# A change to a kernel

A Trainium2 kernel in raw Bass. Each change is traced through the code before it is run; then its result is given, and at the end why.

## The inputs

The reference program's inputs, by name, type and shape:

~~~text
x: float32 [8, 512, 512]
ctx_1024: float32 [8, 512, 512]
mask_BxSxS2_fk0: float32 [8, 512, 512]
L0_xattn_weights: float32 [512, 512]
L0_xattn_bias: float32 [512]
L0_ffn_weight_q: int8 [512, 512]
L0_ffn_weight_scale: float32 [512]
L0_ffn_bias: float32 [512]
~~~

## The kernel

This version passes the check below. Parts that the changes do not touch are left out, as marked.

~~~python
from contextlib import ExitStack
import concourse.bass as bass
from concourse import mybir
F32 = mybir.dt.float32
F32R = mybir.dt.float32r
BF16 = mybir.dt.bfloat16
I8 = mybir.dt.int8
I32 = mybir.dt.int32
ALU = mybir.AluOpType
ACT = mybir.ActivationFunctionType
AX_X = mybir.AxisListType.X
P = 128
D = 512
NT = D // P
BATCHES = 8
ROWS = 512
TILES = BATCHES * ROWS // P
PER_BATCH = ROWS // P
SCORE_DIV = 0.72
LN_EPS = 1e-5
QUANT_EPS = 1e-6
QMAX = 127.0
ROUND_MAGIC = 1.5 * 2.0 ** 23
BODY = 2 * PER_BATCH
PHASE = PER_BATCH
HEAD = -PER_BATCH
LOOP_FIRST = PER_BATCH
LOOPS = (TILES - 2 * PER_BATCH) // BODY
TAIL = LOOP_FIRST + LOOPS * BODY
TAIL_STEPS = PER_BATCH + 2
FILLS = 7
WARM_UPS = 7
LAST_WARM_UPS = 10
LAST = TILES - 1
HALF = D // 2
def exists(base, n):
    return not isinstance(base, int) or 0 <= base + n < TILES
def last_batch(base):
    return isinstance(base, int) and base == TAIL
def slot(n, ring):
    return (PHASE + n) % ring
def wait_count(eng, sem, base, n):
    if isinstance(base, int):
        if base + n > 0:
            eng.wait_ge(sem, base + n)
    else:
        assert LOOP_FIRST + n > 0
        eng.wait_ge(sem, base + n)
def wait_dma(eng, sems, base, n):
    ring = len(sems)
    uses = (PHASE + n) // ring + 1
    eng.wait_ge(sems[slot(n, ring)], base * (16 // ring) + (16 * uses - PHASE * (16 // ring)))
def run_steps(eng, step, tail_steps=TAIL_STEPS):
    for d in range(PER_BATCH, BODY):
        step(HEAD, d)
    with eng.Fori(0, LOOPS) as pair:
        base = eng.snap(pair * BODY + LOOP_FIRST)
        for d in range(BODY):
            step(base, d)
    for d in range(tail_steps):
        step(TAIL, d)
def xattn_ffn_kernel(nc, x, ctx_rows, mask, weights, attn_bias, weight_q, weight_scale, ffn_bias, out):
# ... lines 63 to 66 left out
    with ExitStack() as stack:
        def sb(name, shape, dt=F32):
            return stack.enter_context(nc.sbuf_tensor(name, shape, dt))
        def bank(name):
            return stack.enter_context(nc.psum_tensor(name, [P, D], F32))
        def sem(name):
            return stack.enter_context(nc.semaphore(name))
        def sems(name, n):
            return [sem(f"{name}{i}") for i in range(n)]
# ... lines 76 to 93 left out
        wq_t = sb("wq_t", [P, NT, D], BF16)
        wscale_wide = sb("wscale_wide", [P, D])
        ffn_bias_wide = sb("ffn_bias_wide", [P, D])
# ... lines 97 to 105 left out
        pt_lo = sb("pt_lo", [P, 2, NT, P], F32R)
        x1 = sb("x1", [P, 2, D])
        x1_plus = sb("x1_plus", [P, 2, D])
        x1_neg = sb("x1_neg", [P, 2, D])
        x1_round = sb("x1_round", [P, 2, D])
        x1_int = sb("x1_int", [P, 2, D], BF16)
        xq_t = sb("xq_t", [P, 2, NT, P], BF16)
        ffn_out = sb("ffn_out", [P, 2, D])
        out_tile = sb("out_tile", [P, 2, D])
        ct_hi = sb("ct_hi", [P, 2, NT, ROWS], F32R)
# ... lines 116 to 125 left out
        prob_sum = sb("prob_sum", [P, 4])
        inv_sum = sb("inv_sum", [P, 4])
        stats2 = sb("stats2", [P, 4, 6])
        meanvar2 = sb("meanvar2", [P, 4, 2])
        var_eps2 = sb("var_eps2", [P, 4])
        rstd2 = sb("rstd2", [P, 4])
        abs_max = sb("abs_max", [P, 4])
        q_range = sb("q_range", [P, 4])
        inv_range = sb("inv_range", [P, 4])
        x_scale = sb("x_scale", [P, 4])
        neg_gain = sb("neg_gain", [P, 4])
        last_stats2 = sb("last_stats2", [P, 2, 6])
        ps_scores = bank("ps_scores")
        ps_xt = bank("ps_xt")
        ps_ct = bank("ps_ct")
        ps_vw = bank("ps_vw")
        ps_pt = bank("ps_pt")
        ps_attn = bank("ps_attn")
        ps_ut = bank("ps_ut")
        ps_ffn = bank("ps_ffn")
        first_ct_banks = [ps_ct, ps_vw, ps_pt, ps_attn]
        first_vw_banks = [ps_vw, ps_attn, ps_ut, ps_ffn]
        last_attn_banks = [ps_attn, ps_vw]
        last_ffn_banks = [ps_ffn, ps_xt]
        x_loaded = sems("x_loaded", 8)
        ctx_loaded = sems("ctx_loaded", 4)
        mask_loaded = sems("mask_loaded", 4)
        out_stored = sems("out_stored", 2)
        last_stored = sem("last_stored")
        w_loaded = sems("w_loaded", NT)
        attn_bias_loaded = sem("attn_bias_loaded")
        wq_loaded = sem("wq_loaded")
        wscale_loaded = sem("wscale_loaded")
        ffn_bias_loaded = sem("ffn_bias_loaded")
        fills_done = sem("fills_done")
        ones_ready = sem("ones_ready")
# ... lines 162 to 209 left out
        q_range_ready = sem("q_range_ready")
        inv_range_ready = sem("inv_range_ready")
        x_scale_ready = sem("x_scale_ready")
        neg_gain_ready = sem("neg_gain_ready")
        x1_round_ready = sem("x1_round_ready")
        x1_int_ready = sem("x1_int_ready")
        xq_t_ready = sem("xq_t_ready")
        ffn_out_ready = sem("ffn_out_ready")
        out_ready = sem("out_ready")
        last_attn_done = sem("last_attn_done")
        last_ffn_done = sem("last_ffn_done")
        last_x1_ready = sem("last_x1_ready")
        last_stats2_ready = sem("last_stats2_ready")
        last_ffn_out_ready = sem("last_ffn_out_ready")
        last_out_ready = sem("last_out_ready")
        def col(tile, n):
            k = slot(n, 4)
            return tile[:, k:k + 1]
        def batch_of(n):
            return slot(n, BODY) // PER_BATCH
        def is_tile(base, n, tile):
            return isinstance(base, int) and base + n == tile
        def half_of(h):
            return slice(h * HALF, (h + 1) * HALF)
        def flat(ap):
            return ap.rearrange("p t d -> p (t d)")
        block = stack.enter_context(nc.Block())
        @block.sync
        def _(sp):
            def load_x(tile, k):
                sp.dma_start(x_in[:, k, :], x_rows[bass.ds(tile, P), :]).then_inc(x_loaded[k], 16)
            def load_ctx(tile, k):
                sp.dma_start(ctx_in[:, k, :], ctx_flat[bass.ds(tile, P), :]).then_inc(ctx_loaded[k], 16)
            def load_mask(tile, k):
                sp.dma_start(mask_in[:, k, :], mask_rows[bass.ds(tile, P), :]).then_inc(mask_loaded[k], 16)
# ... lines 245 to 253 left out
            load_x(2 * P, 2)
            with nc.allow_non_contiguous_dma(reason="512 bias values, one per partition and chunk"):
                sp.dma_start(attn_bias_col[:, :], attn_bias.rearrange("(t p) -> p t", p=P)) \
                    .then_inc(attn_bias_loaded, 16)
# ... lines 258 to 260 left out
            def load_ffn_constants():
                sp.dma_start(ffn_bias_wide[:, :], ffn_bias.rearrange("(a d) -> a d", a=1).to_broadcast([P, D])) \
                    .then_inc(ffn_bias_loaded, 16)
                sp.dma_start(wscale_wide[:, :], weight_scale.rearrange("(a d) -> a d", a=1).to_broadcast([P, D])) \
                    .then_inc(wscale_loaded, 16)
            def step(base, d, row):
# ... lines 267 to 281 left out
                if is_tile(base, n, LAST):
                    for h in range(2):
                        sp.wait_ge(last_out_ready, h + 1)
                        sp.dma_start(out_rows[LAST * P:TILES * P, half_of(h)], out_tile[:, slot(n, 2), half_of(h)]) \
                            .then_inc(last_stored, 16)
                elif exists(base, n):
                    wait_count(sp, out_ready, base, n + 1)
                    k = slot(n, 2)
                    sp.dma_start(out_rows[bass.ds(row + n * P, P), :], out_tile[:, k, :]) \
# ... lines 291 to 298 left out
            for d in range(TAIL_STEPS + 2):
                step(TAIL, d, TAIL * P)
            sp.wait_ge(out_stored[0], 16 * (TILES // 2))
            sp.wait_ge(out_stored[1], 16 * (TILES // 2 - 1))
            sp.wait_ge(last_stored, 2 * 16)
        @block.tensor
        def _(pe):
            def warm_up(bank_, products):
                for _ in range(products):
                    nc.tensor.matmul(bank_[:, 0:P], ones[:, :], ones[:, :], start=True, stop=True)
            def transpose4(bank_, src, done, eye=identity):
                for t in range(NT):
                    last = nc.tensor.transpose(bank_[:, t * P:(t + 1) * P], src[:, t * P:(t + 1) * P], eye[:, :])
                last.then_inc(done, 1)
            def product3(bank_, lhs_hi, lhs_lo, rhs_hi, rhs_lo, done, before=None):
                for t in range(NT):
                    if before:
                        before(t)
                    nc.tensor.matmul(bank_, lhs_hi(t), rhs_hi(t), start=(t == 0), stop=False)
                    nc.tensor.matmul(bank_, lhs_hi(t), rhs_lo(t), start=False, stop=False)
                    last = nc.tensor.matmul(bank_, lhs_lo(t), rhs_hi(t), start=False, stop=(t == NT - 1))
                last.then_inc(done, 1)
            def first_scores():
                pe.wait_ge(xt_hi_ready, 1)
# ... lines 323 to 329 left out
                for t in range(NT):
                    last = nc.tensor.matmul(ps_scores[:, :], xt_hi[:, 0, t, :], ct_lo[:, 0, t, :],
                                            start=False, stop=(t == NT - 1))
                last.then_inc(scores_done, 1)
            def ctx_times_w(base, n, bank_):
                j = slot(n, PER_BATCH)
                half = batch_of(n)
                product3(bank_[:, :], lambda t: ct_hi[:, half, t, j * P:(j + 1) * P],
                         lambda t: ct_lo[:, half, t, j * P:(j + 1) * P],
                         lambda t: w_hi[:, t, :], lambda t: w_lo[:, t, :], vw_done,
                         before=(lambda t: pe.wait_ge(w_lo_ready, t + 1)) if is_tile(base, n, 0) else None)
            def bias_times_w():
                pe.wait_ge(bias_lo_ready, 1)
                pe.wait_ge(vw_lo_ready, 2)
                product3(ps_attn[:, :], lambda t: attn_bias_hi[:, t, :], lambda t: attn_bias_lo[:, t, :],
                         lambda t: w_hi[:, t, :], lambda t: w_lo[:, t, :], bias_w_done)
            def turn_ffn_weights():
                pe.wait_ge(identity16_ready, 1)
                pe.wait_ge(wq_rows_ready, 1)
                for i in range(NT):
                    into = (ps_ut, ps_ffn)[i // 2][:, :].bitcast(BF16)
                    for o in range(NT):
                        at = (i % 2) * D + o * P
                        last = nc.tensor.transpose(into[:, at:at + P], wq_rows[:, o, i * P:(i + 1) * P],
                                                   identity16[:, :])
                    if i % 2:
                        last.then_inc(wq_t_done, 1)
            pe.wait_ge(ones_ready, 1)
            warm_up(ps_ffn, WARM_UPS)
            pe.wait_ge(identity_ready, 1)
            for t in range(PER_BATCH):
                if t == PER_BATCH - 1:
                    pe.wait_ge(x_norm_ready, 1)
                    transpose4(ps_xt, x_norm[:, 0, :], xt_done)
                pe.wait_ge(ctx_loaded[t], 16)
                transpose4(first_ct_banks[t], ctx_in[:, t, :], ct_done)
            def step(base, d):
                if is_tile(base, d, 0):
                    first_scores()
                    ctx_times_w(base, d, first_vw_banks[0])
                elif exists(base, d):
                    k = slot(d, 2)
                    half = batch_of(d)
# ... lines 373 to 375 left out
                    wait_count(pe, probs_ready, base, d)
                    product3(ps_scores[:, :], lambda t: xt_hi[:, k, t, :], lambda t: xt_lo[:, k, t, :],
                             lambda t: ct_hi[:, half, t, :], lambda t: ct_lo[:, half, t, :], scores_done)
                if exists(base, d + 1):
                    n = d + 1
                    wait_count(pe, x_norm_ready, base, n + 1)
                    wait_count(pe, xt_lo_ready, base, n)
                    transpose4(ps_xt, x_norm[:, slot(n, 2), :], xt_done)
                if exists(base, d + 4):
                    n = d + 4
                    wait_dma(pe, ctx_loaded, base, n)
                    wait_count(pe, ct_lo_ready, base, n)
                    transpose4(ps_ct, ctx_in[:, slot(n, 4), :], ct_done)
                if is_tile(base, d, 0):
                    ctx_times_w(base, d + 1, first_vw_banks[1])
                def turn_integers(n):
                    wait_count(pe, x1_int_ready, base, n + 1)
                    wait_count(pe, xq_t_ready, base, n)
                    if is_tile(base, n, 0):
                        pe.wait_ge(wq_t_ready, 2)
                    transpose4(ps_ut[:, :].bitcast(BF16), x1_int[:, slot(n, 2), :], ut_done, identity16)
                def attend(n):
                    k1 = slot(n, 2)
                    half1 = batch_of(n)
                    wait_count(pe, pt_lo_ready, base, n + 1)
                    if slot(n, PER_BATCH) == 0:
                        wait_count(pe, vw_lo_ready, base, n + PER_BATCH)
                    wait_count(pe, x1_ready, base, n)
                    if is_tile(base, n, 0):
                        pe.wait_ge(bias_w_ready, 1)
                    if is_tile(base, n, LAST):
                        for h in range(2):
                            product3(last_attn_banks[h][:, 0:HALF],
                                     lambda t: pt_hi[:, k1, t, :], lambda t: pt_lo[:, k1, t, :],
                                     lambda t: vw_hi[:, half1, t, half_of(h)],
                                     lambda t: vw_lo[:, half1, t, half_of(h)], last_attn_done)
                        return
                    product3(ps_attn[:, :], lambda t: pt_hi[:, k1, t, :], lambda t: pt_lo[:, k1, t, :],
                             lambda t: vw_hi[:, half1, t, :], lambda t: vw_lo[:, half1, t, :], attn_done)
                def feed_forward(n):
                    wait_count(pe, xq_t_ready, base, n + 1)
                    wait_count(pe, ffn_out_ready, base, n)
                    if is_tile(base, n, LAST):
                        for h in range(2):
                            for t in range(NT):
                                last = nc.tensor.matmul(last_ffn_banks[h][:, 0:HALF], xq_t[:, slot(n, 2), t, :],
                                                        wq_t[:, t, half_of(h)], start=(t == 0), stop=(t == NT - 1))
                            last.then_inc(last_ffn_done, 1)
                        return
                    for t in range(NT):
                        last = nc.tensor.matmul(ps_ffn[:, :], xq_t[:, slot(n, 2), t, :], wq_t[:, t, :],
                                                start=(t == 0), stop=(t == NT - 1))
                    last.then_inc(ffn_done, 1)
                def turn_probs(n):
                    wait_count(pe, probs_ready, base, n + 1)
                    wait_count(pe, pt_lo_ready, base, n)
                    transpose4(ps_pt, probs[:, slot(n, 2), :], pt_done)
                if last_batch(base):
                    if d > 0 and exists(base, d):
                        feed_forward(d - 3)
                    if exists(base, d - 1):
                        attend(d - 1)
                    if is_tile(base, d - 1, LAST):
                        feed_forward(d - 3)
                    if exists(base, d):
                        turn_probs(d)
                    if is_tile(base, d - 2, LAST):
                        warm_up(ps_scores, LAST_WARM_UPS)
                    turn_integers(d - 2)
                    if not exists(base, d):
                        feed_forward(d - 2)
                else:
                    if exists(base, d - 2):
                        turn_integers(d - 2)
                    if exists(base, d - 1):
                        attend(d - 1)
                    if exists(base, d - 2):
                        feed_forward(d - 2)
                    turn_probs(d)
                if is_tile(base, d, 0):
# ... lines 456 to 458 left out
                if exists(base, d + 4):
                    n = d + 4
                    wait_count(pe, ct_lo_ready, base, n + 1)
                    wait_count(pe, vw_lo_ready, base, n if not is_tile(base, n, PER_BATCH) else d + 1)
                    ctx_times_w(base, n, ps_vw)
                if is_tile(base, d, 1):
# ... lines 465 to 467 left out
        def _(act):
            def split_ctx(n, bank_):
                j = slot(n, PER_BATCH)
                nc.scalar.activation(ct_hi[:, batch_of(n), :, j * P:(j + 1) * P],
                                     bank_[:, :].rearrange("p (t k) -> p t k", t=NT),
                                     ACT.Copy).then_inc(ct_hi_ready, 1)
            def normalise(base, n):
                wait_count(act, shift1_ready, base, n + 1)
                wait_count(act, xt_done, base, n - 1)
                nc.scalar.activation(x_norm[:, slot(n, 2), :], x_in[:, slot(n, 8), :], ACT.Identity,
                                     bias=col(shift1, n), scale=col(rstd1, n)).then_inc(x_norm_ready, 1)
            def split_x(base, n):
                wait_count(act, xt_done, base, n + 1)
                nc.scalar.activation(flat(xt_hi[:, slot(n, 2), :, :]), ps_xt[:, :], ACT.Copy).then_inc(xt_hi_ready, 1)
            def split_vw(base, n, bank_):
                wait_count(act, vw_done, base, n + 1)
                nc.scalar.activation(vw_hi[:, batch_of(n), slot(n, PER_BATCH), :], bank_[:, :],
                                     ACT.Copy).then_inc(vw_hi_ready, 1)
# ... lines 486 to 496 left out
            def step(base, d):
                def clear_integers(n):
                    wait_count(act, ut_done, base, n + 1)
                    wait_count(act, ffn_done, base, n - 1)
                    nc.scalar.activation(flat(xq_t[:, slot(n, 2), :, :]), ps_ut[:, :].bitcast(BF16)[:, 0:D],
                                         ACT.Copy).then_inc(xq_t_ready, 1)
                def round_integers(n):
                    wait_count(act, neg_gain_ready, base, n + 1)
                    nc.scalar.activation(x1_round[:, slot(n, 2), :], x1_neg[:, slot(n, 2), :], ACT.Identity,
                                         bias=round_magic[:, 0:1], scale=col(neg_gain, n)).then_inc(x1_round_ready, 1)
                    wait_count(act, x1_round_ready, base, n + 1)
                    wait_count(act, ut_done, base, n - 1)
                    nc.scalar.activation(x1_int[:, slot(n, 2), :], x1_round[:, slot(n, 2), :], ACT.Copy,
                                         bias=-ROUND_MAGIC).then_inc(x1_int_ready, 1)
                if exists(base, d):
                    wait_count(act, neg_max_ready, base, d + 1)
# ... lines 513 to 538 left out
                if is_tile(base, d, 0):
                    for t in range(2, PER_BATCH):
                        split_vw(base, d + t, first_vw_banks[t])
                    act.wait_ge(bias_w_done, 1)
                    nc.scalar.activation(bias_w[:, :], ps_attn[:, :], ACT.Copy).then_inc(bias_w_ready, 1)
                if exists(base, d - 1) and not is_tile(base, d - 1, LAST):
                    n = d - 1
# ... lines 546 to 559 left out
        def _(dve):
            def lo_part(lo, whole, hi, ready):
                nc.vector.tensor_tensor(lo, whole, hi.bitcast(F32), ALU.subtract).then_inc(ready, 1)
            def split_x(base, n):
                wait_count(dve, xt_hi_ready, base, n + 1)
                lo_part(flat(xt_lo[:, slot(n, 2), :, :]), ps_xt[:, :], flat(xt_hi[:, slot(n, 2), :, :]), xt_lo_ready)
            def split_ctx(base, n, bank_):
                j = slot(n, PER_BATCH)
                wait_count(dve, ct_hi_ready, base, n + 1)
                lo_part(ct_lo[:, batch_of(n), :, j * P:(j + 1) * P], bank_[:, :].rearrange("p (t k) -> p t k", t=NT),
                        ct_hi[:, batch_of(n), :, j * P:(j + 1) * P], ct_lo_ready)
            def split_vw(base, n, bank_):
                j = slot(n, PER_BATCH)
                wait_count(dve, vw_hi_ready, base, n + 1)
                lo_part(vw_lo[:, batch_of(n), j, :], bank_[:, :], vw_hi[:, batch_of(n), j, :], vw_lo_ready)
            def x_statistics(base, n):
                wait_dma(dve, x_loaded, base, n)
                nc.vector.bn_stats(stats1[:, slot(n, 4), :], x_in[:, slot(n, 8), :]).then_inc(stats1_ready, 1)
                wait_count(dve, stats1_ready, base, n + 1)
            def x_mean_var(n):
                nc.vector.bn_aggr(meanvar1[:, slot(n, 4), :], stats1[:, slot(n, 4), :]).then_inc(meanvar1_ready, 1)
            x_statistics(HEAD, PER_BATCH)
            x_mean_var(PER_BATCH)
# ... lines 583 to 588 left out
            for i in range(NT):
                dve.wait_ge(w_hi_ready, i + 1)
                lo_part(w_lo[:, i, :], w_raw[:, i, :], w_hi[:, i, :], w_lo_ready)
            x_statistics(HEAD, PER_BATCH + 2)
            x_mean_var(PER_BATCH + 2)
            def step(base, d):
                def scale_ffn(n):
                    wait_count(dve, ffn_done, base, n + 1)
                    wait_count(dve, x_scale_ready, base, n + 1)
                    if is_tile(base, n, 0):
                        dve.wait_ge(wscale_loaded, 16)
                    wait_count(dve, out_ready, base, n - 1)
                    nc.vector.scalar_tensor_tensor(out=ffn_out[:, slot(n, 2), :], in0=ps_ffn[:, :],
                                                   scalar=col(x_scale, n), in1=wscale_wide[:, :], op0=ALU.mult,
                                                   op1=ALU.mult).then_inc(ffn_out_ready, 1)
                def split_probs(n):
                    wait_count(dve, pt_hi_ready, base, n + 1)
                    lo_part(flat(pt_lo[:, slot(n, 2), :, :]), ps_pt[:, :], flat(pt_hi[:, slot(n, 2), :, :]),
                            pt_lo_ready)
                def quantisation(n):
                    wait_count(dve, x1_neg_ready, base, n + 1)
                    nc.vector.tensor_reduce(col(abs_max, n), x1_neg[:, slot(n, 2), :], AX_X, ALU.max,
                                            apply_absolute_value=True).then_inc(abs_max_ready, 1)
                    wait_count(dve, abs_max_ready, base, n + 1)
                    wait_count(dve, rstd2_ready, base, n + 1)
                    nc.vector.tensor_scalar(col(q_range, n), col(abs_max, n), col(rstd2, n), QUANT_EPS,
                                            ALU.mult, ALU.max).then_inc(q_range_ready, 1)
                    wait_count(dve, q_range_ready, base, n + 1)
                    nc.vector.reciprocal(col(inv_range, n), col(q_range, n)).then_inc(inv_range_ready, 1)
                    nc.vector.tensor_scalar(col(x_scale, n), col(q_range, n), 1.0 / QMAX, None,
                                            ALU.mult).then_inc(x_scale_ready, 1)
                    wait_count(dve, inv_range_ready, base, n + 1)
                    nc.vector.tensor_scalar(col(neg_gain, n), col(inv_range, n), col(rstd2, n), -QMAX,
                                            ALU.mult, ALU.mult).then_inc(neg_gain_ready, 1)
                def residual_last():
                    n = LAST - TAIL
                    dve.wait_ge(x_plus_ready, TILES)
                    dve.wait_ge(inv_sum_ready, TILES)
                    dve.wait_ge(x1_plus_ready, TILES - 2)
                    for h in range(2):
                        dve.wait_ge(last_attn_done, h + 1)
                        nc.vector.scalar_tensor_tensor(out=x1[:, slot(n, 2), half_of(h)], in0=last_attn_banks[h][:, 0:HALF],
                                                       scalar=col(inv_sum, n), in1=x_plus[:, slot(n, 2), half_of(h)],
                                                       op0=ALU.mult, op1=ALU.add).then_inc(last_x1_ready, 1)
                        dve.wait_ge(last_x1_ready, h + 1)
                        nc.vector.bn_stats(last_stats2[:, h, :],
                                           x1[:, slot(n, 2), half_of(h)]).then_inc(last_stats2_ready, 1)
                    dve.wait_ge(last_stats2_ready, 2)
                    nc.vector.bn_aggr(meanvar2[:, slot(n, 4), :],
                                      last_stats2.rearrange("p h s -> p (h s)")).then_inc(meanvar2_ready, 1)
                    dve.wait_ge(meanvar2_ready, TILES)
                    nc.vector.tensor_scalar(x1_neg[:, slot(n, 2), :], x1[:, slot(n, 2), :],
                                            meanvar2[:, slot(n, 4), 0:1], -1.0,
                                            ALU.subtract, ALU.mult).then_inc(x1_neg_ready, 1)
                def round_last():
                    n = LAST - TAIL
                    dve.wait_ge(neg_gain_ready, TILES)
                    nc.vector.tensor_scalar(x1_round[:, slot(n, 2), :], x1_neg[:, slot(n, 2), :], col(neg_gain, n),
                                            ROUND_MAGIC, ALU.mult, ALU.add).then_inc(x1_round_ready, 1)
                    dve.wait_ge(x1_round_ready, TILES)
                    dve.wait_ge(ut_done, TILES - 2)
                    nc.vector.tensor_scalar(x1_int[:, slot(n, 2), :], x1_round[:, slot(n, 2), :], ROUND_MAGIC, None,
                                            ALU.subtract).then_inc(x1_int_ready, 1)
                def finish_last():
                    n = LAST - TAIL
                    dve.wait_ge(x1_plus_ready, TILES)
                    dve.wait_ge(out_ready, TILES - 2)
                    dve.wait_ge(out_stored[1], 16 * (TILES // 2 - 1))
                    for h in range(2):
                        dve.wait_ge(last_ffn_done, h + 1)
                        nc.vector.scalar_tensor_tensor(out=ffn_out[:, slot(n, 2), half_of(h)], in0=last_ffn_banks[h][:, 0:HALF],
                                                       scalar=col(x_scale, n), in1=wscale_wide[:, half_of(h)],
                                                       op0=ALU.mult, op1=ALU.mult).then_inc(last_ffn_out_ready, 1)
                        dve.wait_ge(last_ffn_out_ready, h + 1)
                        nc.vector.tensor_tensor(out_tile[:, slot(n, 2), half_of(h)], ffn_out[:, slot(n, 2), half_of(h)],
                                                x1_plus[:, slot(n, 2), half_of(h)], ALU.add).then_inc(last_out_ready, 1)
                if exists(base, d):
                    wait_count(dve, scores_done, base, d + 1)
                    nc.vector.tensor_reduce(col(neg_max, d), ps_scores[:, :], AX_X, ALU.max,
                                            negate=True).then_inc(neg_max_ready, 1)
                if last_batch(base) and d > 0:
                    quantisation(d - 2)
                if is_tile(base, d - 2, LAST):
                    round_last()
                if exists(base, d + 3):
                    x_statistics(base, d + 3)
                if exists(base, d):
                    wait_count(dve, exp_ready, base, d + 1)
                    wait_dma(dve, mask_loaded, base, d)
                    nc.vector.tensor_tensor(probs[:, slot(d, 2), :], ps_scores[:, :], mask_in[:, slot(d, 4), :],
                                            ALU.mult).then_inc(probs_ready, 1)
                if exists(base, d + 3):
                    x_mean_var(d + 3)
                if exists(base, d):
                    nc.vector.reciprocal(col(inv_sum, d), col(prob_sum, d)).then_inc(inv_sum_ready, 1)
                if exists(base, d + 1):
                    split_x(base, d + 1)
                if exists(base, d + 4):
                    split_ctx(base, d + 4, ps_ct)
                if is_tile(base, d, 0):
                    for t in range(2):
                        split_vw(base, d + t, first_vw_banks[t])
                    dve.wait_ge(ones_ready, 1)
                    dve.wait_ge(attn_bias_loaded, 16)
                    for t in range(NT):
                        nc.vector.tensor_scalar(attn_bias_wide[:, t, :], ones[:, :], attn_bias_col[:, t:t + 1], None,
                                                ALU.mult).then_inc(bias_wide_ready, 1)
                    dve.wait_ge(bias_hi_ready, 1)
                    lo_part(attn_bias_lo[:, :, :], attn_bias_wide[:, :, :], attn_bias_hi[:, :, :], bias_lo_ready)
                if last_batch(base) and d > 0 and exists(base, d):
                    scale_ffn(d - 3)
                if is_tile(base, d - 1, LAST):
                    residual_last()
                    scale_ffn(d - 3)
                elif exists(base, d - 1):
                    n = d - 1
                    wait_count(dve, attn_done, base, n + 1)
                    wait_count(dve, x_plus_ready, base, n + 1)
                    wait_count(dve, inv_sum_ready, base, n + 1)
                    wait_count(dve, x1_plus_ready, base, n - 1)
                    nc.vector.scalar_tensor_tensor(out=x1[:, slot(n, 2), :], in0=ps_attn[:, :], scalar=col(inv_sum, n),
                                                   in1=x_plus[:, slot(n, 2), :], op0=ALU.mult,
                                                   op1=ALU.add).then_inc(x1_ready, 1)
                    if is_tile(base, d, LAST):
                        split_probs(d)
                    wait_count(dve, x1_ready, base, n + 1)
                    nc.vector.bn_stats(stats2[:, slot(n, 4), :], x1[:, slot(n, 2), :]).then_inc(stats2_ready, 1)
                    wait_count(dve, stats2_ready, base, n + 1)
                if exists(base, d - 2) and not last_batch(base):
                    scale_ffn(d - 2)
                if exists(base, d - 1) and not is_tile(base, d - 1, LAST):
                    n = d - 1
                    nc.vector.bn_aggr(meanvar2[:, slot(n, 4), :], stats2[:, slot(n, 4), :]).then_inc(meanvar2_ready, 1)
                if exists(base, d) and not is_tile(base, d, LAST):
                    split_probs(d)
                if is_tile(base, d, 0):
                    for t in range(2, PER_BATCH):
                        split_vw(base, d + t, first_vw_banks[t])
                if exists(base, d - 1) and not last_batch(base):
                    quantisation(d - 1)
                if exists(base, d + 4):
                    split_vw(base, d + 4, ps_vw)
                if is_tile(base, d - 2, LAST):
                    finish_last()
                elif last_batch(base) and not exists(base, d):
                    scale_ffn(d - 2)
            run_steps(dve, step)
        @block.gpsimd
        def _(pool):
            nc.gpsimd.memset(ones[:, :], 1.0).then_inc(ones_ready, 1)
            nc.gpsimd.memset(identity[:, :], 0.0).then_inc(fills_done, 1)
            nc.gpsimd.memset(minus_half[:, :], -0.5).then_inc(fills_done, 1)
            nc.gpsimd.memset(round_magic[:, :], ROUND_MAGIC).then_inc(fills_done, 1)
            nc.gpsimd.memset(scale1[:, 0:1], -1.0).then_inc(fills_done, 1)
            nc.gpsimd.memset(scale1[:, 1:2], SCORE_DIV ** 2).then_inc(fills_done, 1)
            nc.gpsimd.memset(eps1[:, :], LN_EPS * SCORE_DIV ** 2).then_inc(fills_done, 1)
            nc.gpsimd.memset(eps2[:, :], LN_EPS).then_inc(fills_done, 1)
            pool.wait_ge(fills_done, FILLS)
            nc.gpsimd.affine_select(out=identity[:, :], in_=identity[:, :], compare_op=ALU.not_equal, fill=1.0,
                                    base=0, pattern=[[-1, P]], channel_multiplier=1).then_inc(identity_ready, 1)
            pool.wait_ge(identity_ready, 1)
            nc.gpsimd.tensor_copy(identity16[:, :], identity[:, :]).then_inc(identity16_ready, 1)
            def norm_factors(base, n):
                k = slot(n, 4)
                wait_count(pool, meanvar1_ready, base, n + 1)
                nc.gpsimd.tensor_tensor(scaled1[:, k, :], meanvar1[:, k, :], scale1[:, :],
                                        ALU.mult).then_inc(scaled1_ready, 1)
                wait_count(pool, scaled1_ready, base, n + 1)
                nc.gpsimd.tensor_tensor(col(var_eps1, n), scaled1[:, k, 1:2], eps1[:, :],
                                        ALU.add).then_inc(var_eps1_ready, 1)
                wait_count(pool, var_eps1_ready, base, n + 1)
                nc.gpsimd.tensor_tensor(col(rstd1, n), col(var_eps1, n), minus_half[:, :],
                                        ALU.pow).then_inc(rstd1_ready, 1)
                wait_count(pool, rstd1_ready, base, n + 1)
                nc.gpsimd.tensor_tensor(col(shift1, n), scaled1[:, k, 0:1], col(rstd1, n),
                                        ALU.mult).then_inc(shift1_ready, 1)
            for t in range(3):
                norm_factors(HEAD, PER_BATCH + t)
            pool.wait_ge(wq_loaded, 16)
            nc.gpsimd.tensor_copy(flat(wq_rows[:, :, :]), flat(wq_words[:, :, :]).bitcast(I8)) \
                .then_inc(wq_rows_ready, 1)
            def step(base, d):
                def add_up(n):
                    wait_count(pool, ffn_out_ready, base, n + 1)
                    wait_count(pool, x1_plus_ready, base, n + 1)
                    if not isinstance(base, int) or base + n >= 2:
                        wait_dma(pool, out_stored, base, n - 2)
                    nc.gpsimd.tensor_tensor(out_tile[:, slot(n, 2), :], ffn_out[:, slot(n, 2), :],
                                            x1_plus[:, slot(n, 2), :], ALU.add).then_inc(out_ready, 1)
                if exists(base, d + 3):
                    norm_factors(base, d + 3)
                if exists(base, d):
                    wait_dma(pool, x_loaded, base, d)
                    if is_tile(base, d, 0):
                        pool.wait_ge(bias_w_ready, 1)
                    wait_count(pool, x1_ready, base, d - 1)
                    nc.gpsimd.tensor_tensor(x_plus[:, slot(d, 2), :], x_in[:, slot(d, 8), :], bias_w[:, :],
                                            ALU.add).then_inc(x_plus_ready, 1)
                if last_batch(base) and d > 0 and exists(base, d):
                    add_up(d - 3)
                if exists(base, d - 1):
                    n = d - 1
                    wait_count(pool, meanvar2_ready, base, n + 1)
                    nc.gpsimd.tensor_tensor(col(var_eps2, n), meanvar2[:, slot(n, 4), 1:2], eps2[:, :],
                                            ALU.add).then_inc(var_eps2_ready, 1)
                    wait_count(pool, var_eps2_ready, base, n + 1)
                    nc.gpsimd.tensor_tensor(col(rstd2, n), col(var_eps2, n), minus_half[:, :],
                                            ALU.pow).then_inc(rstd2_ready, 1)
                    if is_tile(base, n, LAST):
                        add_up(n - 2)
                    if is_tile(base, n, 0):
                        pool.wait_ge(ffn_bias_loaded, 16)
                    if is_tile(base, n, LAST):
                        pool.wait_ge(last_x1_ready, 2)
                        pool.wait_ge(out_ready, TILES - 2)
                    else:
                        wait_count(pool, x1_ready, base, n + 1)
                    nc.gpsimd.tensor_tensor(x1_plus[:, slot(n, 2), :], x1[:, slot(n, 2), :], ffn_bias_wide[:, :],
                                            ALU.add).then_inc(x1_plus_ready, 1)
                if last_batch(base):
                    if not exists(base, d) and not is_tile(base, d - 2, LAST):
                        add_up(d - 2)
                elif exists(base, d - 2):
                    add_up(d - 2)
            run_steps(pool, step)
_INS = ['x', 'ctx_1024', 'mask_BxSxS2_fk0', 'L0_xattn_weights', 'L0_xattn_bias', 'L0_ffn_weight_q',
        'L0_ffn_weight_scale', 'L0_ffn_bias']
def kernel(**inputs):
    import numpy as _np
    import concourse.bacc as _bacc
    from concourse import mybir as _mybir
    from concourse.bass_utils import run_bass_kernel_spmd as _run
    nc = _bacc.Bacc("TRN2", target_bir_lowering=False, num_devices=1)
    arrays, args = {}, []
    for name in _INS:
# ... lines 824 to 827 left out
        args.append(nc.dram_tensor(f"in_{name}_dram", a.shape, _mybir.dt.from_np(a.dtype), kind="ExternalInput").ap())
    shape = arrays["in_x_dram"].shape
    args.append(nc.dram_tensor("out_0_dram", shape, _mybir.dt.from_np(_np.dtype("float32")),
                               kind="ExternalOutput").ap())
    xattn_ffn_kernel(nc, *args)
    r = _run(nc, [arrays], core_ids=[0])
    return r.results[0]["out_0_dram"]
~~~

## The check

Each version is built for the chip and then run in the instruction-level simulator with its race detector on. The run must end, and the outputs must be finite and agree with the reference within bounds. A version can fail by a data race, a semaphore race, a deadlock, NaN or inf, wrong values, a read of memory that it has not written, or a refusal by the build. The simulator fills memory that was never written with NaN and refuses most reads of bytes that still belong to an earlier tile.

## Change 1, to the kernel above

~~~diff
--- before.py
+++ after.py
@@ -135,6 +135,7 @@
         x_scale = sb("x_scale", [P, 4])
         neg_gain = sb("neg_gain", [P, 4])
         last_stats2 = sb("last_stats2", [P, 2, 6])
+        last_x1_plus = sb("last_x1_plus", [P, D])
         ps_scores = bank("ps_scores")
         ps_xt = bank("ps_xt")
         ps_ct = bank("ps_ct")
@@ -146,7 +147,7 @@
         first_ct_banks = [ps_ct, ps_vw, ps_pt, ps_attn]
         first_vw_banks = [ps_vw, ps_attn, ps_ut, ps_ffn]
         last_attn_banks = [ps_attn, ps_vw]
-        last_ffn_banks = [ps_ffn, ps_xt]
+        last_ffn_banks = [ps_ct, ps_xt]
         x_loaded = sems("x_loaded", 8)
         ctx_loaded = sems("ctx_loaded", 4)
         mask_loaded = sems("mask_loaded", 4)
@@ -219,6 +220,8 @@
         last_attn_done = sem("last_attn_done")
         last_ffn_done = sem("last_ffn_done")
         last_x1_ready = sem("last_x1_ready")
+        last_x1_round_ready = sem("last_x1_round_ready")
+        last_x1_int_ready = sem("last_x1_int_ready")
         last_stats2_ready = sem("last_stats2_ready")
         last_ffn_out_ready = sem("last_ffn_out_ready")
         last_out_ready = sem("last_out_ready")
@@ -229,6 +232,8 @@
             return slot(n, BODY) // PER_BATCH
         def is_tile(base, n, tile):
             return isinstance(base, int) and base + n == tile
+        def ffn_bank(base, n):
+            return ps_scores if is_tile(base, n, LAST - 1) else ps_ffn
         def half_of(h):
             return slice(h * HALF, (h + 1) * HALF)
         def flat(ap):
@@ -389,7 +394,10 @@
                 if is_tile(base, d, 0):
                     ctx_times_w(base, d + 1, first_vw_banks[1])
                 def turn_integers(n):
-                    wait_count(pe, x1_int_ready, base, n + 1)
+                    if is_tile(base, n, LAST):
+                        pe.wait_ge(last_x1_int_ready, 1)
+                    else:
+                        wait_count(pe, x1_int_ready, base, n + 1)
                     wait_count(pe, xq_t_ready, base, n)
                     if is_tile(base, n, 0):
                         pe.wait_ge(wq_t_ready, 2)
@@ -414,7 +422,6 @@
                              lambda t: vw_hi[:, half1, t, :], lambda t: vw_lo[:, half1, t, :], attn_done)
                 def feed_forward(n):
                     wait_count(pe, xq_t_ready, base, n + 1)
-                    wait_count(pe, ffn_out_ready, base, n)
                     if is_tile(base, n, LAST):
                         for h in range(2):
                             for t in range(NT):
@@ -422,8 +429,10 @@
                                                         wq_t[:, t, half_of(h)], start=(t == 0), stop=(t == NT - 1))
                             last.then_inc(last_ffn_done, 1)
                         return
+                    if not is_tile(base, n, LAST - 1):
+                        wait_count(pe, ffn_out_ready, base, n)
                     for t in range(NT):
-                        last = nc.tensor.matmul(ps_ffn[:, :], xq_t[:, slot(n, 2), t, :], wq_t[:, t, :],
+                        last = nc.tensor.matmul(ffn_bank(base, n)[:, :], xq_t[:, slot(n, 2), t, :], wq_t[:, t, :],
                                                 start=(t == 0), stop=(t == NT - 1))
                     last.then_inc(ffn_done, 1)
                 def turn_probs(n):
@@ -440,7 +449,7 @@
                     if exists(base, d):
                         turn_probs(d)
                     if is_tile(base, d - 2, LAST):
-                        warm_up(ps_scores, LAST_WARM_UPS)
+                        warm_up(ps_attn, LAST_WARM_UPS)
                     turn_integers(d - 2)
                     if not exists(base, d):
                         feed_forward(d - 2)
@@ -598,7 +607,7 @@
                     if is_tile(base, n, 0):
                         dve.wait_ge(wscale_loaded, 16)
                     wait_count(dve, out_ready, base, n - 1)
-                    nc.vector.scalar_tensor_tensor(out=ffn_out[:, slot(n, 2), :], in0=ps_ffn[:, :],
+                    nc.vector.scalar_tensor_tensor(out=ffn_out[:, slot(n, 2), :], in0=ffn_bank(base, n)[:, :],
                                                    scalar=col(x_scale, n), in1=wscale_wide[:, :], op0=ALU.mult,
                                                    op1=ALU.mult).then_inc(ffn_out_ready, 1)
                 def split_probs(n):
@@ -644,11 +653,11 @@
                     n = LAST - TAIL
                     dve.wait_ge(neg_gain_ready, TILES)
                     nc.vector.tensor_scalar(x1_round[:, slot(n, 2), :], x1_neg[:, slot(n, 2), :], col(neg_gain, n),
-                                            ROUND_MAGIC, ALU.mult, ALU.add).then_inc(x1_round_ready, 1)
-                    dve.wait_ge(x1_round_ready, TILES)
+                                            ROUND_MAGIC, ALU.mult, ALU.add).then_inc(last_x1_round_ready, 1)
+                    dve.wait_ge(last_x1_round_ready, 1)
                     dve.wait_ge(ut_done, TILES - 2)
                     nc.vector.tensor_scalar(x1_int[:, slot(n, 2), :], x1_round[:, slot(n, 2), :], ROUND_MAGIC, None,
-                                            ALU.subtract).then_inc(x1_int_ready, 1)
+                                            ALU.subtract).then_inc(last_x1_int_ready, 1)
                 def finish_last():
                     n = LAST - TAIL
                     dve.wait_ge(x1_plus_ready, TILES)
@@ -661,7 +670,7 @@
                                                        op0=ALU.mult, op1=ALU.mult).then_inc(last_ffn_out_ready, 1)
                         dve.wait_ge(last_ffn_out_ready, h + 1)
                         nc.vector.tensor_tensor(out_tile[:, slot(n, 2), half_of(h)], ffn_out[:, slot(n, 2), half_of(h)],
-                                                x1_plus[:, slot(n, 2), half_of(h)], ALU.add).then_inc(last_out_ready, 1)
+                                                last_x1_plus[:, half_of(h)], ALU.add).then_inc(last_out_ready, 1)
                 if exists(base, d):
                     wait_count(dve, scores_done, base, d + 1)
                     nc.vector.tensor_reduce(col(neg_max, d), ps_scores[:, :], AX_X, ALU.max,
@@ -670,6 +679,8 @@
                     quantisation(d - 2)
                 if is_tile(base, d - 2, LAST):
                     round_last()
+                    scale_ffn(d - 4)
+                    scale_ffn(d - 3)
                 if exists(base, d + 3):
                     x_statistics(base, d + 3)
                 if exists(base, d):
@@ -699,7 +710,6 @@
                     scale_ffn(d - 3)
                 if is_tile(base, d - 1, LAST):
                     residual_last()
-                    scale_ffn(d - 3)
                 elif exists(base, d - 1):
                     n = d - 1
                     wait_count(dve, attn_done, base, n + 1)
@@ -730,8 +740,6 @@
                     split_vw(base, d + 4, ps_vw)
                 if is_tile(base, d - 2, LAST):
                     finish_last()
-                elif last_batch(base) and not exists(base, d):
-                    scale_ffn(d - 2)
             run_steps(dve, step)
         @block.gpsimd
         def _(pool):
@@ -794,20 +802,20 @@
                     wait_count(pool, var_eps2_ready, base, n + 1)
                     nc.gpsimd.tensor_tensor(col(rstd2, n), col(var_eps2, n), minus_half[:, :],
                                             ALU.pow).then_inc(rstd2_ready, 1)
-                    if is_tile(base, n, LAST):
-                        add_up(n - 2)
                     if is_tile(base, n, 0):
                         pool.wait_ge(ffn_bias_loaded, 16)
+                    into = x1_plus[:, slot(n, 2), :]
                     if is_tile(base, n, LAST):
+                        into = last_x1_plus[:, :]
                         pool.wait_ge(last_x1_ready, 2)
-                        pool.wait_ge(out_ready, TILES - 2)
                     else:
                         wait_count(pool, x1_ready, base, n + 1)
-                    nc.gpsimd.tensor_tensor(x1_plus[:, slot(n, 2), :], x1[:, slot(n, 2), :], ffn_bias_wide[:, :],
+                    nc.gpsimd.tensor_tensor(into, x1[:, slot(n, 2), :], ffn_bias_wide[:, :],
                                             ALU.add).then_inc(x1_plus_ready, 1)
                 if last_batch(base):
-                    if not exists(base, d) and not is_tile(base, d - 2, LAST):
-                        add_up(d - 2)
+                    if is_tile(base, d - 2, LAST):
+                        add_up(d - 4)
+                        add_up(d - 3)
                 elif exists(base, d - 2):
                     add_up(d - 2)
             run_steps(pool, step)
~~~

### Trace

1. The diff in order:
   - SBUF `last_x1_plus` [P, D] is added (2 KiB per partition), and `last_ffn_banks` becomes `[ps_ct, ps_xt]`.
   - Semaphores `last_x1_round_ready` and `last_x1_int_ready` are added.
   - `ffn_bank` gives `ps_scores` for tile 30, otherwise `ps_ffn`.
   - PE `turn_integers(LAST)` waits on the new semaphore.
   - `feed_forward` drops the `ffn_out_ready` wait for tiles 30 and 31, and tile 30 writes `ps_scores`.
   - The last warm-up writes `ps_attn` instead of `ps_scores`.
   - `scale_ffn` reads `ffn_bank`.
   - `round_last` increments the new semaphores, and `finish_last` reads `last_x1_plus`.
   - DVE's `scale_ffn` of tiles 29 and 30 moves behind `round_last`.
   - Pool's `x1_plus` for tile 31 goes to `last_x1_plus` without the `out_ready` wait, and `add_up` of 29 and 30 moves to d=5.

2. Numbers: TILES=32, LOOPS=3, TAIL=28, LAST=31, tail d=0..5. PE in the tail:
   - d=3: ff(28), attend(30), turn_probs(31), turn_integers(29).
   - d=4: attend(31), ff(29), turn_integers(30), ff(30).
   - d=5: warm_up, turn_integers(31), ff(31).

   No tile is lost or doubled on PE.

3. Is `ps_scores` free when ff(30) writes it? Its last users are tile 31's exp and the `probs` multiply. `turn_probs(31)` on PE waits `probs_ready` >= 32, and DVE waits `exp_ready` before that multiply. That wait precedes ff(30) on PE, so the bank is free. DVE reads it after `ffn_done` >= 31, and no later score product exists. Closed.

4. Are `ps_ct` and `ps_xt` free for ff(31)?
   - `ps_ct` last held tile 31's context, at base 20, d=7. There PE waits `ct_lo_ready` >= 32 before `ctx_times_w`.
   - `ps_xt` was last read by `split_x(31)` on DVE at d=2. PE's d=3 wait on `probs_ready` >= 32 comes from a later DVE instruction, and the Trainium skill's SBUF/PSUM material describes VectorE's queue as strict FIFO (the PSUM page). The ACT read precedes it through `xt_hi_ready`.

   Both are free.

5. Is `ps_ffn` safe with the late reads? ff(29) still waits `ffn_out_ready` >= 29, which is scale_ffn(28) at DVE d=3. Nobody writes `ps_ffn` after ff(29), so scale_ffn(29) at d=5 reads the right product after `ffn_done` >= 30.

6. DVE and Pool counts.
   - `scale_ffn` runs tiles 26, 27, 28 at d=1..3, then 29 and 30 at d=5. `add_up` has the same sequence.
   - scale_ffn(29) waits `out_ready` >= 28 and scale_ffn(30) waits 29; add_up(28) at Pool d=3 supplies 29. No cycle forms.
   - `finish_last` waits `out_ready` >= 30, which is add_up(29), so `ffn_out` slot 1 is free. `out_stored[1]` >= 240 is 15 stores of odd tiles, so `out_tile` slot 1 is free.
   - Total `out_ready` reaches 31, as tile 31 uses `last_out_ready`.

7. Does the late add_up(29) find its data? It reads `x1_plus` slot 1. Tile 31 would have overwritten that slot, but now goes to `last_x1_plus`, written in full [P, D] by Pool and read by DVE after `x1_plus_ready` >= 32. Tile 30 wrote slot 0 at Pool d=3 behind add_up(28). Tile 31's read of `x1` waits `last_x1_ready` >= 2. Closed.

8. Does moving scale_ffn(29) take away an order that `x1_neg`, `x1_round` or `x1_int` slot 1 needed?
   - `residual_last` and `round_last` overwrite slot 1 of tile 29. DVE waits `last_attn_done` >= 1, from PE attend(31). PE ran turn_integers(29) at d=3 before it, which waited `x1_int_ready` >= 30. So ACT has finished both reads for tile 29.
   - `x1_int` slot 1 is guarded by `ut_done` >= 30.
   - The new semaphores have one incrementer each, and PE waits 1 on the second. The shared counts now end at 31, and no printed wait asks 32 of them.

9. The warm-up in `ps_attn`. It writes `bank_[:, 0:P]`, columns 0..127. attend(31) with h=0 wrote `last_attn_banks[0][:, 0:HALF]`, that is `ps_attn` columns 0..255. DVE reads them in `residual_last` with `in0=last_attn_banks[h][:, 0:HALF]`, which increments `last_x1_ready`. What makes PE wait for that read?
   - `last_x1_ready` is waited on by DVE and Pool in the printed lines, never by PE.
   - ff(29): `xq_t_ready` >= 30 and `ffn_out_ready` >= 29. The latter is scale_ffn(28) at DVE d=3, before `residual_last` at d=4.
   - turn_integers(30): `x1_int_ready` >= 31 and `xq_t_ready` >= 30. ACT's `round_integers` for tile 30 waits `neg_gain_ready` >= 31. DVE gives that in `quantisation(d - 2)` at d=4, placed above `residual_last`.
   - ff(30): `xq_t_ready` >= 31. ACT's `clear_integers` waits `ut_done` >= 31 (PE itself) and `ffn_done` >= 29.
   - warm_up has no wait of its own, and turn_integers(31), with `last_x1_int_ready`, comes after it.

10. Did the removed wait supply this order? Before, ff(30) waited `ffn_out_ready` >= 30, the increment of scale_ffn(29), which DVE issued right after `residual_last()`. Both pieces are gone: the wait is skipped for tile 30 and scale_ffn(29) now sits at d=5. Could ACT carry the order by a route in its left-out lines? Its tile-30 work rests on printed waits that precede the residual, and its printed `d - 1` branch excludes LAST. No printed path leads from the residual read to the warm-up.

11. Consequence. If DVE is late, PE's `start=True` products put 128.0 into columns 0..127 while tile 31's attention is still to be read. Even with other columns, one bank and quadrant touched by PE write and DVE read is a collision by the Trainium skill's PSUM page. The work between attend(31) and warm_up makes a clash in time less likely, but it is not an order.

12. Weighing. Slots, counts, the banks of ff(30) and ff(31), and `last_x1_plus` all close, and no deadlock shows. The warm-up write to `ps_attn` against `residual_last`'s read is unordered in the printed lines. A race detector should report that pair before any value comparison. The residual doubt is an ordering in ACT's left-out lines. The forecast is a data race.

Verdict before the run: it fails with a data race (chance of passing: 13 in 100).

### Result

The version failed with a data race.

~~~text
PsumBankConflict: PSUM bank conflict (core 0): PE WRITE(ps_attn) and the earlier DVE READ(ps_attn) both use PSUM bank 5, partitions 0-31, and nothing orders them: the earlier instruction is DVE instruction #575 and engine PE is only synchronized with DVE instructions through #574.
Prior Instruction I-2687 : DVE TensorScalarPtr wait:S[last_attn_done]>=1 out=[dt.float32@x1_set+512:[[1024, 128], [1, 256]]] in=[dt.float32@ps_attn_set:[[512, 128], [1, 256]], dt.float32@inv_sum_set+3:[[4, 128], [1, 1]], dt.float32@x_plus_set+512:[[1024, 128], [1, 256]]] op0=AluOpType.mult reverse0=False op1=AluOpType.add reverse1=False apply_transpose=False is_tensor_scalar_addr=False is_scalar_tensor_tensor=True is_tensor_tensor_scan=False negate_second_output=False  update:S[last_x1_ready]++1
Current Instruction I-1551 :  PE Matmult out=[dt.float32@ps_attn_set:[[512, 128], [1, 128]]] in=[dt.float32@ones_set:[[128, 128], [1, 128]], dt.float32@ones_set:[[128, 128], [1, 128]]] start_tensor_calc=True stop_tensor_calc=True tile_size=(128, 128) tile_position=(0, 0) 
~~~

## Trying a fix

Step 9 found this fault. DVE instruction #575 is the h=0 read of `ps_attn` columns 0..255 that increments `last_x1_ready`; the PE write over 128 columns is a warm-up product. PE is synchronized only through #574. The warm-up needs an already drained bank.

~~~diff
--- before.py
+++ after.py
@@ -450,5 +450,5 @@
                         turn_probs(d)
                     if is_tile(base, d - 2, LAST):
-                        warm_up(ps_attn, LAST_WARM_UPS)
+                        warm_up(ps_ct, LAST_WARM_UPS)
                     turn_integers(d - 2)
                     if not exists(base, d):
~~~

`ps_ct` last held tile 31's context, and PE waited `ct_lo_ready` >= 32 at base 20, d=7, behind both split reads. The warm-up values are replaced by the `start=True` products of `feed_forward(LAST)` on the same queue, and DVE reads only after `last_ffn_done`. No count, wait or allocation changes. The remaining risk is a second fault in the d=5 tail that the early stop hid, perhaps in left-out ACT or SP lines; the printed waits there close. Chance of passing: 90 in 100.

The patched version passed the check.

The pass confirms that the warm-up in `ps_ct` is ordered and that the rest of the change holds in the check; the patched version was not run on a chip. The patch cures the fault, gives up only `ps_attn` as scratch bank and adds no wait. "The warm-up needs an already drained bank" is too strong: a PE wait on `last_x1_ready` >= 1 before it would also order the write, but would tie the warm-up to DVE.

## Why change 1 failed

The deciding rule is that two engines may use one PSUM bank and quadrant only in an order that the code supplies. In the kernel before the change the warm-up used `ps_scores`, away from the residual's banks. The Trainium skill's PSUM page makes the pair a chip hazard as well: an overlap raises `PSUM_COLLISION`, and a warm-up product landing before the read would replace unread attention sums. How often timing would allow either was not run.

The trace in hindsight. Step 9 decided it, by following each PE wait back to a DVE instruction placed before `residual_last`. Step 10 added the lost wait, and its recount holds: for n=2 in the tail the count is 28 + 2 = 30, which scale_ffn(29) supplied. Step 10 left one doubt, since part of ACT's step is left out; the message settles it, as the checker found no order by any route. The patched version differs from the failing one only in the warm-up bank, so its pass settles for the check that the moved banks, `last_x1_plus` and the two new semaphores are ordered.

To carry over. When a product moves to another PSUM bank, or a wait in front of it is removed, find the last access of that bank by each other engine. Then trace the writer's remaining waits to that access or to a later compute instruction or drain in the same engine's queue; an instruction before it does not order it.
